# A change to a kernel

A Trainium2 kernel in raw Bass. Each change is traced through the code before it is run; then its result is given, and at the end why.

## The inputs

From the reference program:

~~~python
kernel_name = 'mk_flamingo_gated_d1_seqx_r4_0a0707'
~~~

The reference program's inputs, by name, type and shape:

~~~text
x: float32 [4, 1024, 256]
ctx_768: float32 [4, 154, 192]
mask_BxS2_bk0: bool [4, 154]
g_xattn: float32 [1]
g_ffn: float32 [1]
L0_xattn_W_q: float32 [256, 512]
L0_xattn_W_k: float32 [192, 512]
L0_xattn_W_v: float32 [192, 512]
L0_xattn_W_o: float32 [512, 256]
L0_xattn_b_o: float32 [256]
L0_ffn_gate_w: float32 [32, 256]
L0_ffn_e_bias: float32 [32]
L0_ffn_up_w: float32 [32, 128, 256]
L0_ffn_down_w: float32 [32, 256, 128]
L0_ffn_shared_up_w: float32 [512, 256]
L0_ffn_shared_down_w: float32 [256, 512]
~~~

## The kernel

This version passes the check below. Parts that the changes do not touch are left out, as marked.

~~~python
from contextlib import ExitStack
import concourse.bass as bass
from concourse import mybir
F32 = mybir.dt.float32
BF16 = mybir.dt.bfloat16
I32 = mybir.dt.int32
U32 = mybir.dt.uint32
U8 = mybir.dt.uint8
ALU = mybir.AluOpType
ACT = mybir.ActivationFunctionType
AX_X = mybir.AxisListType.X
P = 128
EPS = 1e-5
BIG = 3.0e38
RSQRT_MAGIC = 1597463007.0
ROUTED_SCALE = 2.5
N_TOK, D = 4096, 256
NB, J = 4, 154
NH, DH, INNER = 8, 64, 512
KC, MC = D // P, INNER // P
NE, NG, GE, TOPG, TOPK = 32, 8, 4, 4, 6
NT = N_TOK // P
TB = 4
NBLK = NT // TB
JP = 160
NCH = NH * JP // P
N_WIN = 8
BANK_H = (3, 2, 3)
BANK_0 = (0, 3, 5)
HALVES = ((0, 4), (1, 5), (2, 6), (3, 7))
REGION = N_TOK + P
N_TILES = 224
N_PAIRS = N_TILES // 2
DUMMY = NE * REGION
WIN = P + J + P
V_SIZE = N_WIN * P
V_AT = NT * D
K_AT = V_AT + NB * V_SIZE
PROB_AT = K_AT + MC * NB * J
Q_AT = PROB_AT + NCH * P
ATT_AT = Q_AT + MC * P
TAIL = NE * 512
RING_BANKS = (0, 1, 2, 3, 4, 5, 7)
FIRST_Q = 11
HEAD_ORDER = ((0, 0), (1, 1), (0, 1), (1, 2), (2, 2), (3, 3), (2, 3), (3, 4), (4, 5), (5, 6), (4, 6), (5, 7), (6, 7),
              (7, 8), (6, 8), (7, 9))
# ... lines 47 to 53 stand in the diff
ROW_0 = DUMMY - TOPK * N_TOK
EARLY, EARLY_PAIRS, XT_EARLY = 8, 8, 6
SEG_END = (EARLY, EARLY, 12, 16, 20, 24, 28, 30, 31, NT)
NSEG = len(SEG_END)
NTAB = -(-NSEG // 4)
C_ALL = C_UP + 4 * NTAB
TABLES = [(4 * a, min(4, NSEG - 4 * a) * NE) for a in range(NTAB)]
DONE = [-(-((TOPK * P * t + NE * (P - 1)) // P) // 2) for t in SEG_END[:-1]]
assert (TOPK * P * EARLY - NE * (P - 1)) // P >= 2 * EARLY_PAIRS
PART_READY = {0: DONE[1], 8: DONE[2], 12: DONE[3], 16: DONE[4], 20: DONE[5], 24: DONE[6]}
PART_LOAD = {DONE[1] + 5 + 12 * t // 5: t for t in range(24)}
PART_LOAD.update({DONE[6] + 5 + 2 * i: 24 + i for i in range(4)})
STORED = sum(p + 13 < N_PAIRS for p in PART_LOAD)
N_EARLY, N_LAST = len(PART_LOAD), NT - SEG_END[6]
ROWS_T, UP, DOWN = 1, 3, 5
LATE = [(i, s) for i in range(FULL, NBLK) for s in range(8) if i >= GAP or s >= 4][:-TB]
SHARED_STEP = {1 + 27 * k // 7: task for k, task in enumerate(LATE)}
def flamingo_block(nc, x, ctx_t, mask, g_xattn, g_ffn, w_q, w_k, w_v, w_o, b_o, gate_t, e_bias,
                   w_sh, w_moe, consts, out):
    x_tiles = x.rearrange("(t p) d -> p t d", p=P)
    out_tiles = out.rearrange("(t p) d -> t p d", p=P)
    rows = nc.dram_tensor("routed_rows", [DUMMY + NE * P + P, ROW], F32, kind="Internal").ap()
    parts = nc.dram_tensor("token_parts", [TOPK * N_TOK + N_TILES * P, D], F32, kind="Internal").ap()
    part_tiles = parts[0:TOPK * N_TOK, :].rearrange("(t p k) d -> t p (k d)", p=P, k=TOPK)
    with ExitStack() as ctx:
        def sb(name, shape, dt):
            return ctx.enter_context(nc.sbuf_tensor(name, shape, dt))
# ... lines 81 to 83 left out
        x_all = sb("x_all", [P, NT, D], F32)
        big = sb("big", [P, TAIL + 4 * TB * P + TB * ROW + 432], F32)
        x_in = big[:, 0:V_AT].rearrange("p (t d) -> p t d", t=NT)
        v_all = [big[:, V_AT + b * V_SIZE:V_AT + (b + 1) * V_SIZE] for b in range(NB)]
# ... lines 88 to 95 left out
        cst = sb("cst", [P, C_ALL], F32)
        ident = cst[:, C_EYE:C_EYE + P]
        iota_e = cst[:, C_IOTA:C_IOTA + NE]
        base_e = cst[:, C_BASE:C_BASE + NE]
        iota_t = cst[:, C_TILE:C_TILE + N_TILES]
        bias_e = sb("bias_e", [P, NE], F32)
        bias_o = sb("bias_o", [P, D], F32)
        gates = sb("gates", [P, 2], F32)
        tanh_g = sb("tanh_g", [P, 2], F32)
        tri_bf = sb("tri_bf", [P, P], BF16)
        ones_bf = sb("ones_bf", [P, P], BF16)
        pad_row = sb("pad_row", [P, ROW], F32)
        st1 = sb("st1", [P, 4, 6], F32)
        mv1 = sb("mv1", [P, NT, 2], F32)
        rstd1 = sb("rstd1", [P, NT], F32)
        nwt = sb("nwt", [P, 3, NT], F32)
        st2 = sb("st2", [P, 6], F32)
        mask_bf = sb("mask_bf", [P, NB, J], BF16)
        mv2 = sb("mv2", [P, 2 * TB, 2], F32)
        rstd2 = sb("rstd2", [P, TB], F32)
        x_n1 = sb("x_n1", [P, 2, D], F32)
        x1t = sb("x1t", [P, KC, P], F32)
        x_n2 = sb("x_n2", [P, 8, ROW], F32)
        mid = sb("mid", [P, 12 * ROW + 2 * 1024], F32)
        ring = mid[:, 0:12 * ROW].rearrange("p (r j d) -> p r j d", r=6, j=2)
        hid = sb("hid", [P, 2, 4, TB * P], F32)
        h_late = hid[:, 1, :, :]
        h_odd = big[:, TAIL:TAIL + 4 * TB * P].rearrange("p (s n) -> p s n", s=4)
        h_shared = [h_late, h_odd] * 3 + [h_late, h_late]
        x_n2b = big[:, TAIL + 4 * TB * P:TAIL + 4 * TB * P + TB * ROW].rearrange("p (t d) -> p t d", t=TB)
        hid_0 = hid[:, 0, :, :].rearrange("p s n -> p (s n)")
        att = sb("att", [P, 3 * NCH * P], F32)
        prob = [att[:, 0:NCH * P], att[:, NCH * P:2 * NCH * P], big[:, PROB_AT:Q_AT]]
# ... lines 129 to 136 stand in the diff
        sums = big[:, 0:N_LAST * TOPK * D].rearrange("p (r k d) -> p r k d", r=N_LAST, k=TOPK)
        parts_sb = [a.rearrange("p (k d) -> p k d", k=TOPK) for a in (
            big[:, TAIL:TAIL + TOPK * D], big[:, TAIL + TOPK * D:TAIL + 2 * TOPK * D],
            x_n2[:, :, :].rearrange("p t d -> p (t d)")[:, 0:TOPK * D])]
        nmax = sb("nmax", [P, 2, NH], F32)
        esum = sb("esum", [P, 2, NH], F32)
        rsum = sb("rsum", [P, 2, NH], F32)
        exp_t = sb("exp_t", [P, P], F32)
        score = sb("score", [P, TB, NE], F32)
        biased = sb("biased", [P, TB, NE], F32)
        mx = sb("mx", [P, TB, 16], F32)
        mn = sb("mn", [P, TB, 16], F32)
        grp = sb("grp", [P, 4, TB, NG], F32)
        best = sb("best", [P, TB, 8], F32)
        group_2 = sb("group_2", [P, TB, 12], F32)
# ... lines 152 to 168 stand in the diff
        run_d = sb("run_d", [P, NE], F32)
        run_h = sb("run_h", [P, NE], F32)
# ... lines 171 to 189 stand in the diff
        skip = sb("skip", [P, NTAB], F32)
        row_i = sb("row_i", [1, N_TILES], I32)
        exp_i = sb("exp_i", [1, N_TILES], I32)
        end_i = sb("end_i", [1, NE], I32)
        flat = hid[:, :, :, :].rearrange("p a s n -> p (a s n)")
        wk, wv, wq, wo = [flat[:, i * 1024:(i + 1) * 1024].rearrange("p (c n) -> p c n", c=n)
                          for i, n in enumerate((2, 2, KC, MC))]
        ctx_w = mid[:, 0:2 * NB * WIN].rearrange("p (c b w) -> p c b w", c=2, b=NB)
        s_x = [sem(f"x_loaded_{i}") for i in range(4)]
        s_wk = sem("key_weights_loaded")
        s_wv = sem("value_weights_loaded")
        s_ctx = [sem(f"context_loaded_{i}") for i in range(2)]
        s_wq = sem("query_output_weights_loaded")
        s_const = sem("constants_loaded")
        s_mrow = sem("mask_row_loaded")
        s_sh = sem("shared_weights_loaded")
        s_we = [sem(f"expert_weights_loaded_{i}") for i in range(3)]
        s_clr = sem("buffers_cleared")
        s_ready = sem("constants_ready")
        s_tanh = sem("tanh_ready")
        s_mask = sem("mask_row_ready")
# ... lines 211 to 246 left out
        s_sel = sem("selection_ready")
        s_rk = sem("rank_psum")
        s_rkr = sem("rank_taken")
        s_slot = sem("slots_ready")
# ... lines 251 to 265 left out
        s_pick = sem("row_weights_ready")
# ... lines 267 to 274 left out
        def normed_blk(b):
            return norm_sets[b % 3 if b < NBLK - 1 else 3]
        def normed(t):
            return normed_blk(t // TB)[:, t % TB, :]
        def xt(p):
            return xt_early[p % 2] if p < XT_EARLY else xt_late[:, p % 2, :]
        block = ctx.enter_context(nc.Block())
        def map_groups():
            for b in range(0, NB, 2):
# ... lines 284 to 292 left out
        def _(sp):
# ... lines 294 to 301 left out
            sp.dma_start(rows[DUMMY:DUMMY + NE * P, :].rearrange("(t p) d -> p t d", p=P),
                         pad_row[:].unsqueeze(1).broadcast_to([P, NE, ROW])).then_inc(s_zf, 16)
# ... lines 304 to 310 left out
            regs = [[sp.alloc_register(f"sp_row_{i}_{j}") for j in range(4)] for i in range(4)]
            for q in range(NE // 4):
                sp.load(regs[q % 4], end_i[0:1, 4 * q:4 * q + 4])
                for j in range(4):
                    at = sp.snap(regs[q % 4][j], min_val=0, max_val=DUMMY)
                    sp.dma_start(rows[bass.ds(at, P), :], pad_row[:]).then_inc(s_zf, 16)
# ... lines 317 to 320 left out
            def load_rows(p):
                if p % 2 == 0:
                    sp.load(regs[p // 2 % 4], row_i[0:1, 2 * p:2 * p + 4])
                if p >= 6:
                    sp.wait_ge(s_step, ROWS_T + p - 6)
                    sp.wait_ge(s_pick, (p - 6) // 2 + 1)
                for j in range(2):
                    at = sp.snap(regs[p // 2 % 4][p % 2 * 2 + j], min_val=0, max_val=DUMMY + NE * P)
                    sp.dma_start(ring[:, p % 6, j, :], rows[bass.ds(at, P), :]).then_inc(s_ld[p % 6], 16)
# ... lines 330 to 352 left out
        def _(pool):
            for c in range(2):
                nc.gpsimd.memset(ctx_w[:, c, :, 0:P], 0.0)
                nc.gpsimd.memset(ctx_w[:, c, :, P + J:WIN], 0.0)
            for r in range(3):
                nc.gpsimd.memset(prob[r].rearrange("p (h j) -> p h j", h=NH)[:, :, J:JP], 0.0)
            nc.gpsimd.memset(pad_row[:], 0.0)
            for r in range(3):
                nc.gpsimd.memset(norm_sets[r][:, :, R_BASE:ROW], 0.0)
# ... lines 362 to 373 left out
            def normalise(T):
                pool.wait_ge(s_rs, T + 1)
                p3 = prob[T % 3].rearrange("p (h j) -> p h j", h=NH)[:, :, 0:J]
                nc.gpsimd.tensor_tensor(p3, p3, rsum[:, T % 2, :].unsqueeze(2).broadcast_to([P, NH, J]),
                                        ALU.mult).then_inc(s_pn, 1)
# ... lines 379 to 386 left out
            def scatter(i):
                t, k = i // TOPK, i % TOPK
                if t % TB == 0 and k == 0:
                    pool.wait_ge(s_slot, t // TB + 1)
                nc.gpsimd.indirect_dma_start(
                    rows, bass.IndirectOffsetOnAxis(ap=slots[:, t, k:k + 1], axis=0), normed(t), None
# ... lines 393 to 408 left out
            for p in range(N_PAIRS):
                pool.wait_ge(s_ey[p % 2], p // 2 + 1)
                pool.wait_ge(s_step, min(DOWN + p + 1, N_PAIRS + 4))
                for j in range(2):
                    nc.gpsimd.indirect_dma_start(
                        parts, bass.IndirectOffsetOnAxis(ap=place[:, p // 2 % 8, p % 2 * 2 + j:p % 2 * 2 + j + 1], axis=0),
                        y_sb[p % 8][:, j * D:(j + 1) * D], None,
                        bounds_check=bound, oob_is_err=False).then_inc(s_ys[p % 8], 16)
        @block.scalar
        def _(act):
            A = nc.scalar
            for b in range(0, NB, 2):
                for c in range(2):
                    act.dma_start(ctx_w[:, c, b:b + 2, P:P + J],
                                  ctx_t[:, c, b * J:(b + 2) * J].rearrange("p (b j) -> p b j", b=2)).then_inc(s_ctx[b // 2], 16)
            act.dma_start(gates[:, 0:1], g_xattn.partition_broadcast(P)).then_inc(s_const, 16)
            act.dma_start(gates[:, 1:2], g_ffn.partition_broadcast(P)).then_inc(s_const, 16)
            act.dma_start(cst[:], consts).then_inc(s_const, 16)
# ... lines 427 to 429 left out
            act.dma_start(mask_u8, mask.rearrange("b j -> (b j)").partition_broadcast(P)).then_inc(s_mrow, 16)
            act.wait_ge(s_const, 16 * 6)
            A.activation(tanh_g[:], gates[:], ACT.Tanh).then_inc(s_tanh, 1)
# ... lines 433 to 439 left out
            for g, (kind, b, n) in enumerate(groups):
# ... lines 441 to 448 left out
                if g == 8:
                    act.wait_ge(s_wq, 32)
                    A.activation(wo, wo, ACT.Copy, scale=tanh_g[:, 0:1]).then_inc(s_wos, 1)
                if kind == "k":
                    A.activation(k_all[:, n, 2 * b * J:2 * (b + 1) * J], ps[:, bank, 0:2 * J], ACT.Copy,
                                 scale=DH ** -0.5).then_inc(s_ma, 1)
                else:
                    A.activation(v_all[b][:, 512 * n:512 * n + 512], ps[:, bank, :], ACT.Copy).then_inc(s_ma, 1)
            def exps(T, q):
# ... lines 458 to 460 left out
                for i in range(BANK_H[q]):
                    h = BANK_0[q] + i
                    ins = A.activation(prob[T % 3][:, h * JP:h * JP + J], ps[:, q, i * J:(i + 1) * J], ACT.Exp,
                                       bias=nmax[:, T % 2, h:h + 1], accum_out=esum[:, T % 2, h:h + 1])
                ins.then_inc(s_exp, 1)
            def normalise(T):
                act.wait_ge(s_rs, T + 1)
                for h in range(NH):
                    p1 = prob[T % 3][:, h * JP:h * JP + J]
                    ins = A.activation(p1, p1, ACT.Copy, scale=rsum[:, T % 2, h:h + 1])
# ... lines 471 to 503 left out
            def logits_exp(b):
# ... lines 505 to 507 left out
                A.activation(exp_t[:], ps[:, 5, 0:P], ACT.Exp, scale=-1.0).then_inc(s_le, 1)
# ... lines 509 to 543 left out
                act.wait_ge(s_step, ROWS_T + p)
                if p == XT_EARLY:
                    act.wait_ge(s_sca[1], 16 * 24 * 3)
                A.activation(xt(p), ps[:, p % 2, :], ACT.Copy).then_inc(s_xts, 1)
            regs = [[act.alloc_register(f"act_exp_{i}_{j}") for j in range(4)] for i in range(2)]
            def copy_up(p):
                if p == 0:
                    act.wait_ge(s_row, 1)
                    for i in range(3):
                        act.wait_ge(s_we[i], 16)
                if p % 2 == 0:
                    act.load(regs[p // 2 % 2], exp_i[0:1, 2 * p:2 * p + 4])
                for j in range(2):
                    e = act.snap(regs[p // 2 % 2][p % 2 * 2 + j], min_val=0, max_val=NE - 1)
                    ins = A.activation(w_up[p % 2][:, j, :], w_exp[:, bass.ds(e, 1), 0:256].rearrange("p a n -> p (a n)"), ACT.Copy)
                ins.then_inc(s_ewu, 1)
            def save_out(p):
                act.wait_ge(s_step, DOWN + p)
                act.wait_ge(s_pick, p // 2 + 1)
                if p == 6:
                    act.wait_ge(s_sca[1], 16 * 24 * 2)
                if p >= 8:
# ... lines 566 to 572 stand in the diff
                    for i in range(8):
                        act.wait_ge(s_ys[i], 32 * -(-(PART_READY[t] - i) // 8))
                if t == 0:
                    act.wait_ge(s_dn2, 4)
                if t >= 3:
                    act.wait_ge(s_fin, t - 2)
                act.dma_start(parts_sb[t % 3].rearrange("p k d -> p (k d)"), part_tiles[t]).then_inc(s_pl[t % 3], 16)
            for p in range(2):
                save_rows_t(p)
                copy_up(p)
            for p in range(N_PAIRS + 2):
                if p + 2 < N_PAIRS:
                    save_rows_t(p + 2)
                    copy_up(p + 2)
                if p >= 2 and p % 2 == 0:
                    save_out(p - 2)
                if p in SHARED_STEP and SHARED_STEP[p][1] < 4:
                    hidden_late(*SHARED_STEP[p])
                if p in PART_LOAD:
                    load_parts(PART_LOAD[p])
            for t in range(NT - N_LAST, NT):
# ... lines 594 to 596 left out
        def _(dve):
            V = nc.vector
            def newton(var, y, a, half, tmp):
                V.tensor_scalar(a, var, EPS, None, ALU.add)
                V.tensor_scalar(half, var, EPS, -0.5, ALU.add, ALU.mult)
                dve.drain()
                V.tensor_scalar(tmp.bitcast(I32), a.bitcast(I32), 1, None, ALU.logical_shift_right)
                dve.drain()
                V.tensor_scalar(y.bitcast(I32), tmp.bitcast(I32), -1.0, RSQRT_MAGIC, ALU.mult, ALU.add)
                dve.drain()
                for _ in range(3):
                    V.tensor_tensor(a, y, y, ALU.mult)
                    dve.drain()
                    V.tensor_tensor(a, a, half, ALU.mult)
                    dve.drain()
                    V.scalar_tensor_tensor(y, a, 1.5, y, ALU.add, ALU.mult)
                    dve.drain()
# ... lines 614 to 616 left out
            V.tensor_scalar(mask_bf[:].rearrange("p b j -> p (b j)"), mask_u8, -1.0, BIG / DH, ALU.add, ALU.mult).then_inc(s_mask, 1)
            V.tensor_copy(tri_bf[:], cst[:, C_TRI:C_TRI + P])
            V.tensor_scalar(bias_o[:], bias_o[:], tanh_g[:, 0:1], None, ALU.mult)
            dve.wait_ge(s_clr, 1)
            V.memset(pad_row[:, R_BASE:R_BASE + 1], 1.0).then_inc(s_ready, 1)
# ... lines 622 to 628 left out
            def norm_in_scale(a, b):
                dve.drain()
                n = slice(a, b)
                newton(mv1[:, n, 1], rstd1[:, n], nwt[:, 0, n], nwt[:, 1, n], nwt[:, 2, n])
            def norm_in(T):
                if T >= 2:
                    dve.wait_ge(s_hx, T - 1)
                V.tensor_scalar(x_n1[:, T % 2, :], x_in[:, T, :], mv1[:, T, 0:1], rstd1[:, T:T + 1],
                                ALU.subtract, ALU.mult).then_inc(s_xn1, 1)
            for g, (kind, b, n) in enumerate(groups):
# ... lines 639 to 642 left out
                if kind == "k":
                    V.tensor_scalar(k_all[:, n, 2 * b * J:2 * (b + 1) * J], ps[:, bank, 0:2 * J], DH ** -0.5, None,
                                    ALU.mult).then_inc(s_mv, 1)
# ... lines 646 to 656 left out
                    norm_in_scale(4, 8)
            def maxima(T, q):
                if q == 0:
                    dve.wait_ge(s_sc, T + 1)
                h, n = BANK_0[q], BANK_H[q]
                V.tensor_reduce(nmax[:, T % 2, h:h + n], ps[:, q, 0:n * J].rearrange("p (a j) -> p a j", a=n),
                                op=ALU.max, axis=AX_X, negate=True).then_inc(s_max, 1)
            def invert(T):
                dve.wait_ge(s_exp, 3 * T + 3)
                V.reciprocal(rsum[:, T % 2, :], esum[:, T % 2, :]).then_inc(s_rs, 1)
            def normalise(T):
                p3 = prob[T % 3].rearrange("p (h j) -> p h j", h=NH)[:, :, 0:J]
                V.tensor_tensor(p3, p3, rsum[:, T % 2, :].unsqueeze(2).broadcast_to([P, NH, J]), ALU.mult).then_inc(s_pnv, 1)
            def residual(T):
                dve.wait_ge(s_av, T + 1)
                dve.wait_ge(s_xb, T + 1)
                V.tensor_tensor(x_all[:, T, :], ps[:, 7, 0:D], x_all[:, T, :], ALU.add).then_inc(s_x1, 1)
                dve.drain()
                V.bn_stats(st2[:], x_all[:, T, :])
                dve.drain()
                V.bn_aggr(mv2[:, T % (2 * TB), :], st2[:])
# ... lines 678 to 720 stand in the diff
                for i in range(TB):
                    T = TB * b + i
                    V.tensor_scalar(normed(T)[:, 0:D], x_all[:, T, :], mv[:, i, 0:1], rstd2[:, i:i + 1],
                                    ALU.subtract, ALU.mult).then_inc(s_xn2, 1)
            def add_shared(i, h):
                dve.wait_ge(s_dn, 2 * i + h + 1)
                x2 = x_all[:, TB * i + 2 * h:TB * i + 2 * h + 2, :].rearrange("p t d -> p (t d)")
                V.scalar_tensor_tensor(x2, ps[:, 6 + h, :], tanh_g[:, 1:2], x2, ALU.mult, ALU.add).then_inc(s_acc, 1)
            def add_late(t):
                dve.wait_ge(s_dn2, t - TB * FULL + 1)
                V.scalar_tensor_tensor(x_all[:, t, :], ps[:, 5, t % 2 * D:(t % 2 + 1) * D], tanh_g[:, 1:2], x_all[:, t, :],
                                       ALU.mult, ALU.add).then_inc(s_acc2, 1)
            first, other, low, chosen = [grp[:, i, :, :] for i in range(4)]
            def router_groups(b):
                dve.wait_ge(s_lt, b + 1)
                V.tensor_scalar(score[:].rearrange("p t e -> p (t e)"), ps[:, 5, 0:P], 1.0, None, ALU.add)
                dve.drain()
                V.reciprocal(score[:], score[:])
                dve.drain()
                V.tensor_tensor(biased[:], score[:], bias_e[:].unsqueeze(1).broadcast_to([P, TB, NE]), ALU.add)
                dve.drain()
# ... lines 742 to 752 left out
            def router_select(b):
                for i in range(TB):
                    V.max(best[:, i, :], group_2[:, i, :])
                dve.drain()
                V.memset(best[:, :, TOPG:8], -BIG)
                dve.drain()
                for i in range(TB):
                    V.match_replace(group_r[:, i, :], best[:, i, :], group_2[:, i, :], -2.0e38)
                dve.drain()
                V.tensor_tensor(chosen, group_r[:, :, 0:NG], group_2[:, :, 0:NG], ALU.not_equal)
                dve.drain()
                V.tensor_tensor(masked[:, :, 0:NE].rearrange("p t (g e) -> p t g e", g=NG),
                                biased[:].rearrange("p t (g e) -> p t g e", g=NG),
                                chosen.unsqueeze(3).broadcast_to([P, TB, NG, GE]), ALU.mult)
                dve.drain()
                V.tensor_scalar(masked[:, :, 0:NE], masked[:, :, 0:NE], 0.0, None, ALU.add)
                dve.drain()
                for i in range(TB):
                    V.max(best[:, i, :], masked[:, i, :])
                dve.drain()
                V.memset(best[:, :, TOPK:8], -BIG)
                dve.drain()
                for i in range(TB):
                    V.match_replace(masked_r[:, i, :], best[:, i, :], masked[:, i, :], -2.0e38)
# ... lines 777 to 782 stand in the diff
                V.tensor_reduce(run_d[:], sel[:].rearrange("p t e -> p e t"), op=ALU.add, axis=AX_X)
# ... lines 784 to 796 stand in the diff
                    V.tensor_tensor(run[:, seg * NE:(seg + 1) * NE], live, sel[:, 3, :], ALU.subtract)
                if TB * b + 2 in SEG_END:
                    seg = SEG_END.index(TB * b + 2) + 1
                    V.tensor_tensor(run[:, seg * NE:(seg + 1) * NE], live, run_h[:], ALU.subtract)
                if TB * (b + 1) in SEG_END[:-1]:
                    seg = SEG_END.index(TB * (b + 1)) + 1
# ... lines 803 to 830 stand in the diff
                        maxima(T, q)
                if T - 1 in DVE_NORM:
                    dve.drain()
                    normalise(T - 1)
                if T < 6:
                    stats(8 + 4 * T)
                    stats(10 + 4 * T)
                if T == 2:
                    norm_in_scale(8, 20)
                if T == 5:
                    norm_in_scale(20, NT)
                if T >= 3:
                    residual(T - 3)
                if T + 2 < NT:
                    norm_in(T + 2)
                if T % 4 == 1 and T >= 9:
                    router_slots((T - 9) // 4)
                if T == NT + 2:
                    V.memset(x_n2c[:, :, R_BASE:ROW], 0.0)
                if T % 4 == 2 and T >= 6:
                    norm_out((T - 6) // 4)
                if T % 4 == 3 and T >= 7:
                    router_groups((T - 7) // 4)
                if T % 4 == 0 and T >= 8:
                    router_select((T - 8) // 4)
                if T < NT:
                    invert(T)
            add_shared(0, 0)
            add_shared(0, 1)
            router_groups(7)
# ... lines 861 to 867 stand in the diff
            V.tensor_tensor(tiles_i, ps[:, 4, 0:4 * NTAB], cst[:, C_UP:C_UP + 4 * NTAB], ALU.add)
            dve.drain()
            V.tensor_scalar(tiles_i, tiles_i, 7, None, ALU.logical_shift_right)
            dve.drain()
            V.tensor_copy(tiles_c.rearrange("p s a n -> p (s a n)"), tiles_i)
            dve.drain()
            V.tensor_tensor(tiles_bf[:], tiles_c[:, 0, :, :], tiles_c[:, 1, :, :], ALU.subtract)
            V.tensor_tensor(tiles_f, tiles_c[:, 0, :, :], tiles_c[:, 1, :, :], ALU.subtract).then_inc(s_til, 1)
            V.tensor_scalar(spill, iota_t, float(P), cst[:, C_PAD:C_PAD + 1], ALU.mult, ALU.add)
            dve.drain()
            V.tensor_scalar(tile_key[:], spill, float(ROW_0 + 1 - TOPK * N_TOK), None, ALU.add)
            dve.wait_ge(s_cum, 1)
            V.tensor_copy(cum[:], ps[:, 4, 64:64 + 2 * NTAB:2])
            dve.drain()
            V.tensor_tensor(excl[:], cum[:], tiles_f[:, :, 0], ALU.subtract)
            V.tensor_tensor(skip[:], tiles_c[:, 0, :, 0], cum[:], ALU.subtract)
            dve.drain()
            for a, (_, n) in enumerate(TABLES):
                V.tensor_scalar(skip_m[0:n, a * P:(a + 1) * P], skip[0:n, a:a + 1].broadcast_to([n, P]), float(P),
                                cst[0:n, C_SEG:C_SEG + 1], ALU.mult, ALU.add)
                V.tensor_scalar(inside[0:n, a, 0:N_TILES], cst[0:n, C_TILE:C_TILE + N_TILES], excl[0:n, a:a + 1], None, ALU.is_ge)
            dve.drain()
            for a, (_, n) in enumerate(TABLES):
                V.scalar_tensor_tensor(inside[0:n, a, 0:N_TILES], cst[0:n, C_TILE:C_TILE + N_TILES], cum[0:n, a:a + 1],
                                       inside[0:n, a, 0:N_TILES], ALU.is_lt, ALU.mult).then_inc(s_pst, 1)
            dve.wait_ge(s_tab, 1)
            V.tensor_tensor(tile_key[:], tile_key[:], ps[:, 5, 0:N_TILES], ALU.add)
            V.tensor_copy(exp_i[:], ps[0:1, 5, 256:256 + N_TILES])
            dve.drain()
# ... lines 897 to 903 stand in the diff
                        dve.wait_ge(s_ys[p % 8], 32 * (p // 8 - 1))
                r = ring[:, 2 * q % 6:2 * q % 6 + 2, :, :].rearrange("p a j d -> p (a j) d")
                V.tensor_tensor(is_e[:], r[:, :, R_ID:R_ID + TOPK], tile_key[:, 4 * q:4 * q + 4].unsqueeze(2).broadcast_to([P, 4, TOPK]),
# ... lines 907 to 918 stand in the diff
                V.tensor_scalar(r, h, 0.0, None, ALU.max)
                dve.drain()
                V.scalar_tensor_tensor(h_t[:, p % 2, :], h, 0.0, r, ALU.max, ALU.mult).then_inc(s_eht, 1)
            def save_out(p):
                dve.wait_ge(s_step, DOWN + p)
                if p == 7:
# ... lines 925 to 931 stand in the diff
            def add_parts(t, step):
                g = parts_sb[t % 3]
                if step == 0:
                    dve.wait_ge(s_pl[t % 3], 16 * (t // 3 + 1))
                    V.tensor_tensor(g[:, 0:3, :], g[:, 0:3, :], g[:, 3:6, :], ALU.add)
                elif step == 1:
                    V.tensor_tensor(g[:, 0, :], g[:, 0, :], g[:, 1, :], ALU.add)
                    V.tensor_tensor(x_all[:, t, :], x_all[:, t, :], g[:, 2, :], ALU.add)
                else:
                    V.tensor_tensor(x_all[:, t, :], x_all[:, t, :], g[:, 0, :], ALU.add).then_inc(s_fin, 1)
            for p in range(N_PAIRS + 2):
                if p < N_PAIRS:
                    relu_square(p)
                if p >= 3 and p % 2:
                    save_out(p - 2)
                if p % 2 == 0 and p < N_PAIRS:
                    pick_rows(p // 2)
                if p in SHARED_STEP and SHARED_STEP[p][1] >= 4:
                    add_late(TB * SHARED_STEP[p][0] + SHARED_STEP[p][1] - 4)
                for step in (2, 1, 0):
                    if p - 3 - step in PART_LOAD:
# ... lines 953 to 962 left out
            for t in range(NT - N_LAST, NT):
# ... lines 964 to 970 left out
                V.tensor_tensor(x_all[:, t, :], ps[:, t % 4, 0:D], x_all[:, t, :], ALU.add).then_inc(s_fin, 1)
        @block.tensor
        def _(pe):
# ... lines 974 to 976 left out
            def normed_1_t(T):
# ... lines 978 to 982 left out
                for c in range(KC):
                    ins = nc.tensor.transpose(ps[:, 6, c * P:(c + 1) * P], x_n1[:, T % 2, c * P:(c + 1) * P], ident)
# ... lines 985 to 992 left out
            for g, (kind, b, n) in enumerate(groups):
# ... lines 994 to 996 left out
                if kind == "k":
                    if n == 0:
                        pe.wait_ge(s_ctx[b], 32)
                    for c in range(2):
                        ins = M(ps[:, bank, 0:2 * J], wk[:, c, n * P:(n + 1) * P], ctx_w[:, c, 2 * b:2 * b + 2, P:P + J],
# ... lines 1002 to 1025 left out
            def mask_row(b, q):
                r = slice(0, DH) if q == 0 else slice(DH, 2 * DH)
                return M(ps[:, q, 0:BANK_H[q] * J].rearrange("p (h j) -> p h j", j=J), ones_bf[r, :],
                         mask_bf[r, b:b + 1, :].broadcast_to([DH, BANK_H[q], J]), start=True, stop=False,
                         skip_group_check=True)
            def head(b, m, half):
                h = HALVES[m][half]
                q = 0 if h < BANK_0[1] else 1 if h < BANK_0[2] else 2
                r = slice(half * DH, (half + 1) * DH)
                at = (h - BANK_0[q]) * J
                return M(ps[:, q, at:at + J], q_t[r, m, :], k_all[r, m, b * J:(b + 1) * J], start=False, stop=True,
                         skip_group_check=True)
            def scores(T):
                b = T // (NT // NB)
# ... lines 1040 to 1073 left out
            def heads_out(T):
                b = T // (NT // NB)
                if T >= 1:
                    pe.wait_ge(s_x1, T)
                for i, (h, c) in enumerate(HEAD_ORDER):
# ... lines 1079 to 1081 left out
                    ins = M(ps[h % 2 * DH:(h % 2 + 1) * DH, 7, h // 2 * P:(h // 2 + 1) * P], v_all[b][:, at:at + DH],
                            prob_t[:, c * P:(c + 1) * P], start=c * P <= h * JP, stop=(c + 1) * P >= h * JP + J,
# ... lines 1084 to 1086 left out
            def attn_out(T):
# ... lines 1088 to 1090 left out
                for m in range(MC):
                    ins = M(ps[:, 7, 0:D], att_t[:, m * P:(m + 1) * P], wo[:, m, :], start=m == 0, stop=m == MC - 1,
# ... lines 1093 to 1117 left out
            def ranks(b):
                pe.wait_ge(s_sel, b + 1)
                if b >= 1:
                    pe.wait_ge(s_slot, b)
                o = ps[:, 5, 0:P].rearrange("p (t e) -> p t e", t=TB)
                M(o, tri_bf[:], sel[:], start=True, stop=False, skip_group_check=True)
                M(o, ones_bf[:], live.unsqueeze(1).broadcast_to([P, TB, NE]), start=False, stop=False, skip_group_check=True)
                for i in range(TB - 1):
                    ins = M(o[:, i + 1:TB, :], ones_bf[:], sel[:, i:i + 1, :].broadcast_to([P, TB - 1 - i, NE]),
# ... lines 1127 to 1141 left out
            def down(i, h):
# ... lines 1143 to 1148 left out
                for t in (2 * h, 2 * h + 1):
                    for s in range(4):
                        ins = M(ps[:, 6 + h, t % 2 * D:(t % 2 + 1) * D], h_shared[i][:, s, t * P:(t + 1) * P], down_sh[:, s, :],
# ... lines 1152 to 1160 left out
            def down_late(t):
# ... lines 1162 to 1166 left out
                for s in range(4):
                    ins = M(ps[:, 5, t % 2 * D:(t % 2 + 1) * D], h[:, s, t % TB * P:(t % TB + 1) * P], down_sh[:, s, :],
# ... lines 1169 to 1216 left out
            pe.wait_ge(s_slot, NBLK)
            for a, (s, n) in enumerate(TABLES):
                for i in range(2):
                    at = 2 * (i * NTAB + a)
# ... lines 1221 to 1225 left out
            for a, (_, n) in enumerate(TABLES):
# ... lines 1227 to 1229 left out
                ins = M(ps[0:n, 4, at:at + 2], cst[0:n, C_CUM:C_CUM + n], tiles_f[0:n, a, :], start=a == 0, stop=True,
# ... lines 1231 to 1234 left out
            for a, (_, n) in enumerate(TABLES):
                pe.wait_ge(s_pst, a + 1)
                M(ps[:, 5, 0:N_TILES], skip_m[0:n, a * P:(a + 1) * P], inside[0:n, a, 0:N_TILES], start=a == 0,
                  stop=a == NTAB - 1, skip_group_check=True)
            for a, (_, n) in enumerate(TABLES):
                ins = M(ps[0:2, 5, 256:256 + N_TILES], cst[0:n, C_EXP:C_EXP + 2], inside[0:n, a, 0:N_TILES], start=a == 0,
                        stop=a == NTAB - 1, skip_group_check=True)
# ... lines 1242 to 1249 left out
            regs = [[pe.alloc_register(f"pe_exp_{i}_{j}") for j in range(4)] for i in range(2)]
# ... lines 1251 to 1259 left out
            def expert(p, j):
                return pe.snap(regs[p // 2 % 2][p % 2 * 2 + j], min_val=0, max_val=NE - 1)
            def expert_up(p):
                pe.wait_ge(s_xts, p + 1)
                pe.wait_ge(s_ewu, p + 1)
                for j in range(2):
                    for c in range(KC):
                        ins = M(ps[:, 2 + p % 2, j * P:(j + 1) * P], w_up[p % 2][:, j, c * P:(c + 1) * P],
# ... lines 1268 to 1270 left out
            def expert_down(p):
                if p % 2 == 0:
                    pe.load(regs[p // 2 % 2], exp_i[0:1, 2 * p:2 * p + 4])
# ... lines 1274 to 1278 left out
                for j in range(2):
                    e = expert(p, j)
                    ins = M(ps[:, 6 + p % 2, j * D:(j + 1) * D], h_t[:, p % 2, j * P:(j + 1) * P],
                            w_exp[:, bass.ds(e, 1), 256:512].rearrange("p a n -> p (a n)"),
# ... lines 1283 to 1302 left out
            for t in range(N_LAST):
                pe.wait_ge(s_pl2[t], 16)
                for k in range(2, TOPK):
                    ins = M(ps[:, t, 0:D], ident, sums[:, t, k, :], start=k == 2, stop=k == TOPK - 1)
# ... lines 1307 to 1309 left out
def kernel(x, ctx_768, mask_BxS2_bk0, g_xattn, g_ffn, L0_xattn_W_q, L0_xattn_W_k, L0_xattn_W_v, L0_xattn_W_o,
# ... lines 1311 to 1330 left out
    sdn = np.asarray(L0_ffn_shared_down_w).reshape(D, 4, P).transpose(2, 1, 0).reshape(P, -1)
# ... lines 1332 to 1343 left out
    consts[NE:2 * NE, C_UP + 2 * NTAB:C_UP + 2 * NTAB + 2] = 0
    consts[:, C_DST:C_UP] = (np.arange(P)[:, None, None] * TOPK + np.arange(TB)[:, None] * P * TOPK + np.arange(TOPK)).reshape(P, -1)
    arrays = {
        "x": x.reshape(-1, D),
        "ctx_t": by_rows(np.asarray(ctx_768).transpose(2, 0, 1).reshape(-1, NB * J), 2),
# ... lines 1349 to 1354 left out
        "w_sh": np.concatenate([sup, sdn], axis=1),
        "w_moe": np.concatenate([ups, downs], axis=2),
# ... lines 1357 to 1368 left out
~~~

## The check

Each version is built for the chip and then run in the instruction-level simulator with its race detector on. The run must end, and the outputs must be finite and agree with the reference within bounds. A version can fail by a data race, a semaphore race, a deadlock, NaN or inf, wrong values, a read of memory that it has not written, or a refusal by the build. The simulator fills memory that was never written with NaN and refuses most reads of bytes that still belong to an earlier tile.

## Change 1, to the kernel above

~~~diff
--- before.py
+++ after.py
@@ -47,7 +47,7 @@
 C_EYE, C_IOTA, C_BASE, C_TRI, C_CUM, C_TILE, C_EXP, C_SEG, C_PAD, C_DST = 0, 128, 160, 192, 320, 448, 672, 673, 674, 675
 C_UP = C_DST + TB * TOPK
 PAUSE = 320
-R_ID, R_W, R_TO, R_BASE, ROW = D, D + TOPK, D + 2 * TOPK, D + 3 * TOPK, D + 3 * TOPK + 2
+R_ID, R_W, R_TO, R_BASE, ROW = D, D + TOPK, D + TOPK + NE, D + 2 * TOPK + NE, D + 2 * TOPK + NE + 2
 GAP, FULL = 5, 3
 DVE_NORM = tuple(t for t in range(10, NT) if t % 4 in (2, 3))
 ACT_NORM = tuple(t for t in range(10, NT) if t % 4 in (0, 1))
@@ -129,8 +129,8 @@
         x_n2c = att[:, 0:TB * ROW].rearrange("p (t d) -> p t d", t=TB)
         prob_t = att[:, 2 * NCH * P:3 * NCH * P]
         xt_late = att[:, 0:1024].rearrange("p (r n) -> p r n", r=2)
-        h_t = att[:, 1616:2128].rearrange("p (r n) -> p r n", r=2)
-        w_up = [att[:, i:i + 512].rearrange("p (j n) -> p j n", j=2) for i in (1104, 2128)]
+        h_t = att[:, 1720:2232].rearrange("p (r n) -> p r n", r=2)
+        w_up = [att[:, i:i + 512].rearrange("p (j n) -> p j n", j=2) for i in (1208, 2232)]
         x2t = [a.rearrange("p (c n) -> p c n", c=KC) for a in (
             hid_0[:, 0:1024], hid_0[:, 1024:2048], mid[:, 0:1024], mid[:, 1024:2048], mid[:, 2048:3072],
             mid[:, 12 * ROW:12 * ROW + 1024], mid[:, 12 * ROW + 1024:12 * ROW + 2048], att[:, 2816:3840])]
@@ -152,17 +152,16 @@
         group_r = sb("group_r", [P, TB, 12], F32)
         masked = sb("masked", [P, TB, NE + 2], F32)
         masked_r = sb("masked_r", [P, TB, NE + 2], F32)
-        hot = sb("hot", [P, TB, TOPK, NE], F32)
-        picked = sb("picked", [P, TB, TOPK, NE], F32)
-        relu = [hot[:, :, :, :].rearrange("p t k e -> p (t k e)")[:, 0:256], x_n1[:, 0, :]]
-        xt_early = [picked[:, :, :, :].rearrange("p t k e -> p (t k e)")[:, 0:512],
-                    hot[:, :, :, :].rearrange("p t k e -> p (t k e)")[:, 256:768]]
+        scratch = [sb(f"scratch_{i}", [P, n], F32) for i, n in enumerate((768, 512))]
+        relu = [scratch[0][:, 0:256], x_n1[:, 0, :]]
+        xt_early = [scratch[1][:, 0:512],
+                    scratch[0][:, 256:768]]
         y_sb = [hid_0[:, i * 512:(i + 1) * 512] for i in range(4)] + [
-            hot[:, :, :, :].rearrange("p t k e -> p (t k e)")[:, 256:768],
-            picked[:, :, :, :].rearrange("p t k e -> p (t k e)")[:, 0:512],
+            scratch[0][:, 256:768],
+            scratch[1][:, 0:512],
             x_n2[:, :, :].rearrange("p t d -> p (t d)")[:, TOPK * D:TOPK * D + 512],
             big[:, TAIL + 2 * TOPK * D:TAIL + 2 * TOPK * D + 512]]
-        mask_u8 = picked[:, :, :, :].rearrange("p t k e -> p (t k e)")[:, 0:NB * J // 4].bitcast(U8)
+        mask_u8 = scratch[1][:, 0:NB * J // 4].bitcast(U8)
         sel = sb("sel", [P, TB, NE], BF16)
         run = sb("run", [P, (NSEG + 1) * NE], BF16)
         live = run[:, NSEG * NE:(NSEG + 1) * NE]
@@ -171,19 +170,19 @@
         total = sb("total", [P, TB], F32)
         key = sb("key", [P, TB, NE], F32)
         slots = sb("slots", [P, NT, TOPK], U32)
-        weight = sb("weight", [P, TB, TOPK], F32)
         tile_key = sb("tile_key", [P, N_TILES], F32)
         to_spill = sb("to_spill", [P, 4], F32)
         is_e = sb("is_e", [P, 4, TOPK], F32)
-        pick = sb("pick", [P, 4, 2, TOPK], F32)
-        pair_w = sb("pair_w", [P, 8, 4, 2], F32)
+        pick = sb("pick", [P, 4, TOPK], F32)
+        picked_to = sb("picked_to", [P, 4], F32)
+        pair_w = sb("pair_w", [P, 8, 4], F32)
         place = sb("place", [P, 8, 4], U32)
         tiles_i = x_n1[:, 0, 0:4 * NTAB].bitcast(I32)
         tiles_f = x_n1[:, 0, 16:16 + 2 * NTAB].rearrange("p (a n) -> p a n", a=NTAB)
         spill = x_n1[:, 1, 0:N_TILES]
         tiles_c = x1t[:, 0, 0:4 * NTAB].rearrange("p (s a n) -> p s a n", s=2, a=NTAB)
         inside = att[:, 1536:1536 + NTAB * 256].rearrange("p (a n) -> p a n", a=NTAB)
-        skip_m = sb("skip_m", [P, NTAB * P], F32)
+        skip_m = scratch[0][:, 0:NTAB * P]
         tiles_bf = sb("tiles_bf", [P, NTAB, 2], BF16)
         cum = sb("cum", [P, NTAB], F32)
         excl = sb("excl", [P, NTAB], F32)
@@ -566,7 +565,7 @@
                     act.wait_ge(s_ys[p % 8], 32 * (p // 8))
                 for j in range(2):
                     ins = A.activation(y_sb[p % 8][:, j * D:(j + 1) * D], ps[:, 6, j * D:(j + 1) * D], ACT.Copy,
-                                       scale=pair_w[:, p // 2 % 8, j, 0:1])
+                                       scale=pair_w[:, p // 2 % 8, j:j + 1])
                 ins.then_inc(s_ey[0], 1)
             def load_parts(t):
                 if t in PART_READY:
@@ -678,43 +677,8 @@
             def norm_out(b):
                 mv, y = mv2[:, b % 2 * TB:(b % 2 + 1) * TB, :], rstd2[:]
                 a, half, tmp = [nwt[:, i, 0:TB] for i in range(3)]
-                r, w = normed_blk(max(b - 1, 0)), weight[:]
-                dve.drain()
-                V.tensor_scalar(a, mv[:, :, 1], EPS, None, ALU.add)
-                V.tensor_scalar(half, mv[:, :, 1], EPS, -0.5, ALU.add, ALU.mult)
-                if b >= 1:
-                    V.tensor_reduce(w, picked[:], op=ALU.add, axis=AX_X)
-                    V.tensor_scalar(r[:, :, R_TO:R_TO + TOPK], cst[:, C_DST:C_DST + TB * TOPK].rearrange("p (t k) -> p t k", t=TB),
-                                    float(TB * (b - 1) * P * TOPK), None, ALU.add)
-                dve.drain()
-                V.tensor_scalar(tmp.bitcast(I32), a.bitcast(I32), 1, None, ALU.logical_shift_right)
-                if b >= 1:
-                    V.tensor_reduce(total[:], w, op=ALU.add, axis=AX_X)
-                dve.drain()
-                V.tensor_scalar(y.bitcast(I32), tmp.bitcast(I32), -1.0, RSQRT_MAGIC, ALU.mult, ALU.add)
-                if b >= 1:
-                    V.tensor_scalar(total[:], total[:], 1e-20, None, ALU.add)
-                dve.drain()
-                V.tensor_tensor(a, y, y, ALU.mult)
-                if b >= 1:
-                    V.reciprocal(total[:], total[:])
-                dve.drain()
-                V.tensor_tensor(a, a, half, ALU.mult)
-                if b >= 1:
-                    V.tensor_scalar(total[:], total[:], tanh_g[:, 1:2], ROUTED_SCALE, ALU.mult, ALU.mult)
-                dve.drain()
-                V.scalar_tensor_tensor(y, a, 1.5, y, ALU.add, ALU.mult)
-                if b >= 1:
-                    V.tensor_tensor(r[:, :, R_W:R_W + TOPK], w, total[:].unsqueeze(2).broadcast_to([P, TB, TOPK]),
-                                    ALU.mult).then_inc(s_slot, 1)
-                dve.drain()
-                for _ in range(2):
-                    V.tensor_tensor(a, y, y, ALU.mult)
-                    dve.drain()
-                    V.tensor_tensor(a, a, half, ALU.mult)
-                    dve.drain()
-                    V.scalar_tensor_tensor(y, a, 1.5, y, ALU.add, ALU.mult)
-                    dve.drain()
+                dve.drain()
+                newton(mv[:, :, 1], y, a, half, tmp)
                 if 3 <= b < NBLK - 1:
                     dve.wait_ge(s_x2p, b - 2)
                     dve.wait_ge(s_sca[b % 3], 16 * 24 * (b // 3))
@@ -777,6 +741,13 @@
                 dve.drain()
                 V.tensor_tensor(sel[:], masked_r[:, :, 0:NE], masked[:, :, 0:NE], ALU.not_equal).then_inc(s_sel, 1)
             def router_slots(b):
+                r = normed_blk(b)
+                w = r[:, :, R_W:R_W + NE]
+                V.tensor_tensor(w, score[:], sel[:], ALU.mult)
+                V.tensor_scalar(r[:, :, R_TO:R_TO + TOPK], cst[:, C_DST:C_DST + TB * TOPK].rearrange("p (t k) -> p t k", t=TB),
+                                float(TB * b * P * TOPK), None, ALU.add)
+                dve.drain()
+                V.tensor_reduce(total[:], w, op=ALU.add, axis=AX_X)
                 dve.wait_ge(s_rk, b + 1)
                 V.tensor_tensor(key[:], ps[:, 5, 0:P].rearrange("p (t e) -> p t e", t=TB),
                                 base_e.unsqueeze(1).broadcast_to([P, TB, NE]), ALU.add).then_inc(s_rkr, 1)
@@ -784,13 +755,16 @@
                 if TB * b + 2 in SEG_END:
                     V.tensor_tensor(run_h[:], sel[:, 2, :], sel[:, 3, :], ALU.add)
                 dve.drain()
+                V.tensor_scalar(total[:], total[:], 1e-20, None, ALU.add)
                 V.tensor_tensor(key[:], key[:], sel[:], ALU.mult)
                 V.tensor_tensor(live, live, run_d[:], ALU.add)
                 dve.drain()
+                V.reciprocal(total[:], total[:])
                 for i in range(TB):
                     V.max(best[:, i, :], key[:, i, :])
                 dve.drain()
-                V.tensor_copy(normed_blk(b)[:, :, R_ID:R_ID + TOPK], best[:, :, 0:TOPK])
+                V.tensor_scalar(total[:], total[:], tanh_g[:, 1:2], ROUTED_SCALE, ALU.mult, ALU.mult)
+                V.tensor_copy(r[:, :, R_ID:R_ID + TOPK], best[:, :, 0:TOPK])
                 V.tensor_scalar(slots[:, TB * b:TB * b + TB, :], best[:, :, 0:TOPK], -1.0, None, ALU.add)
                 if TB * b + 3 in SEG_END:
                     seg = SEG_END.index(TB * b + 3) + 1
@@ -803,28 +777,8 @@
                     V.tensor_copy(run[:, seg * NE:(seg + 1) * NE], live)
                     if TB * (b + 1) == EARLY:
                         V.tensor_copy(run[:, (seg + 1) * NE:(seg + 2) * NE], live)
-                V.tensor_tensor(hot[:], key[:].unsqueeze(2).broadcast_to([P, TB, TOPK, NE]),
-                                best[:, :, 0:TOPK].unsqueeze(3).broadcast_to([P, TB, TOPK, NE]), ALU.is_equal)
-                dve.drain()
-                V.tensor_tensor(picked[:], hot[:], score[:].unsqueeze(2).broadcast_to([P, TB, TOPK, NE]), ALU.mult)
-                dve.drain()
-            def router_weights(b):
-                r = normed_blk(b)
-                w = weight[:]
-                V.tensor_reduce(w, picked[:], op=ALU.add, axis=AX_X)
-                V.tensor_scalar(r[:, :, R_TO:R_TO + TOPK], cst[:, C_DST:C_DST + TB * TOPK].rearrange("p (t k) -> p t k", t=TB),
-                                float(TB * b * P * TOPK), None, ALU.add)
-                dve.drain()
-                V.tensor_reduce(total[:], w, op=ALU.add, axis=AX_X)
-                dve.drain()
-                V.tensor_scalar(total[:], total[:], 1e-20, None, ALU.add)
-                dve.drain()
-                V.reciprocal(total[:], total[:])
-                dve.drain()
-                V.tensor_scalar(total[:], total[:], tanh_g[:, 1:2], ROUTED_SCALE, ALU.mult, ALU.mult)
-                dve.drain()
-                V.tensor_tensor(r[:, :, R_W:R_W + TOPK], w, total[:].unsqueeze(2).broadcast_to([P, TB, TOPK]),
-                                ALU.mult).then_inc(s_slot, 1)
+                dve.drain()
+                V.tensor_tensor(w, w, total[:].unsqueeze(2).broadcast_to([P, TB, NE]), ALU.mult).then_inc(s_slot, 1)
             for T in range(NT + 3):
                 if T < NT:
                     for q in range(3):
@@ -861,7 +815,6 @@
             router_select(7)
             add_shared(1, 0)
             router_slots(7)
-            router_weights(7)
             add_shared(1, 1)
             dve.wait_ge(s_cnt, 1)
             V.scalar_tensor_tensor(end_i[:], ps[0:1, 4, 32:32 + NE], -1.0, base_e[0:1, :], ALU.add, ALU.add).then_inc(s_end, 1)
@@ -897,7 +850,9 @@
             V.tensor_scalar(row_i[:], tile_key[0:1, :], -1.0, None, ALU.add).then_inc(s_row, 1)
             add_shared(2, 0)
             add_shared(2, 1)
+            regs = [[dve.alloc_register(f"dve_exp_{i}_{j}") for j in range(4)] for i in range(2)]
             def pick_rows(q):
+                dve.load(regs[q % 2], exp_i[0:1, 4 * q:4 * q + 4])
                 for p in (2 * q, 2 * q + 1):
                     dve.wait_ge(s_ld[p % 6], 32 * (p // 6 + 1))
                     if q >= 8:
@@ -907,12 +862,14 @@
                                 ALU.is_equal)
                 V.tensor_tensor(to_spill[:], r[:, :, R_BASE], spill[:, 4 * q:4 * q + 4], ALU.mult)
                 dve.drain()
-                V.tensor_tensor(pick[:], r[:, :, R_W:R_W + 2 * TOPK].rearrange("p a (c k) -> p a c k", c=2),
-                                is_e[:].unsqueeze(2).broadcast_to([P, 4, 2, TOPK]), ALU.mult)
-                dve.drain()
-                V.tensor_reduce(pair_w[:, q % 8, :, :], pick[:], op=ALU.add, axis=AX_X)
-                dve.drain()
-                V.tensor_tensor(place[:, q % 8, :], pair_w[:, q % 8, :, 1], to_spill[:], ALU.add).then_inc(s_pick, 1)
+                V.tensor_tensor(pick[:], r[:, :, R_TO:R_TO + TOPK], is_e[:], ALU.mult)
+                for j in range(4):
+                    e = dve.snap(regs[q % 2][j], min_val=0, max_val=NE - 1)
+                    V.tensor_copy(pair_w[:, q % 8, j:j + 1], r[:, j, R_W:R_W + NE][:, bass.ds(e, 1)])
+                dve.drain()
+                V.tensor_reduce(picked_to[:], pick[:], op=ALU.add, axis=AX_X)
+                dve.drain()
+                V.tensor_tensor(place[:, q % 8, :], picked_to[:], to_spill[:], ALU.add).then_inc(s_pick, 1)
             def relu_square(p):
                 dve.wait_ge(s_step, UP + p)
                 h, r = ps[:, 2 + p % 2, 0:256], relu[p % 2]
@@ -925,7 +882,7 @@
                     dve.wait_ge(s_sca[2], 16 * 24 * 2)
                 if p >= 8:
                     dve.wait_ge(s_ys[p % 8], 32 * (p // 8))
-                w = pair_w[:, p // 2 % 8, 2:4, 0]
+                w = pair_w[:, p // 2 % 8, 2:4]
                 V.tensor_tensor(y_sb[p % 8].rearrange("p (j d) -> p j d", j=2),
                                 ps[:, 7, :].rearrange("p (j d) -> p j d", j=2),
                                 w.unsqueeze(2).broadcast_to([P, 2, D]), ALU.mult).then_inc(s_ey[1], 1)
~~~

### Trace

1. The hunks, in order.
- Row constants: R_ID=256, R_W=262, R_TO=268→294, R_BASE=274→300, ROW=276→302. This resizes `big`, `x_n2`, `mid`, `pad_row` and DRAM `rows`.
- `h_t` and `w_up` move inside `att`.
- `hot`/`picked` become `scratch[0]` (768) and `scratch[1]` (512), and `skip_m` becomes `scratch[0][:, 0:384]`. `weight` goes, `picked_to` is new, and `pick` and `pair_w` shrink.
- ACT `save_out` takes `pair_w[..., j:j+1]` as its scale.
- `norm_out` loses the weight work for block b-1 and its `s_slot` increment.
- `router_slots` gains `w = score*sel`, the R_TO fill, the total chain and the `s_slot` increment.
- `router_weights` and its call go.
- `pick_rows` loads registers from `exp_i` and copies the weight at column `R_W+e`. DVE `save_out` follows.

2. Space. Growth in floats is `big` 104, `x_n2` 208, `mid` 312, `pad_row` 26 and `picked_to` 4, or 654. Savings are `hot`+`picked` 1536-1280=256, `weight` 24, `pick` 24, `pair_w` 32 and `skip_m` 384, or 720. The net is -66 floats, so the total does not grow.

3. Does the longer row run into a neighbour inside `att`? `x_n2c` is 0:1208. `w_up[0]` is 1208:1720, `h_t` 1720:2232, `w_up[1]` 2232:2744, and the last `x2t` starts at 2816. These are disjoint. `inside` is 1536:2304 and overlaps `w_up` and `h_t`. However, `copy_up(0)` waits `s_row`, which follows `dve.wait_ge(s_tab, 1)`, after the table matmuls. `prob[1]` starts at 1280, past `x_n2c`. This closes.

4. `big` and `mid`. `x_n2b` is 18432:19640, and `big` ends at 20072. `y_sb[7]` is 19456:19968 and overlaps `x_n2b`; the DVE `save_out` wait on `s_sca[2]` at p=7 covers the scatters that read it. In `mid`, the ring takes 3624 and `ctx_w` takes 2*4*410=3280, below the `x2t` pieces at 3624. In `x_n2` (2416 floats), parts use 0:1536 and `y_sb[6]` uses 1536:2048. All fit.

5. Can `skip_m` in `scratch[0]` be overwritten while PE reads it? The other users are `relu[0]` (0:256), `xt_early[1]` and `y_sb[4]` (256:768). All need loaded expert rows, hence `row_i`, which DVE writes after `s_tab`. The Trainium skill states that matmuls complete in program order, so the semaphore on the last table matmul covers the `skip_m` reads. `mask_u8` in `scratch[1]` is consumed long before `xt_early[0]`. This closes.

6. `s_slot` count. Before: `norm_out(1..7)` gave 7 and `router_weights(7)` gave 1. After: `router_slots(0..7)` gives 8. PE's `pe.wait_ge(s_slot, NBLK)` needs 8. Each increment now comes earlier, after `key` has read bank 5 and `live` is updated, with drains between. `slots` and R_ID are written before the last `dve.drain()`, so the scatter sees them. There is no deadlock.

7. Is the destination set free in `router_slots(b)`? `norm_out(b)` ran three iterations earlier and waited `s_sca[b % 3]` for b=3..6, so the earlier scatters are done. For b=7 the set is `x_n2c`. PE transposes read columns 0:D, while the new writes start at 256.

8. The total chain: `w` written, drain, reduce, drain, `+1e-20`, drain, reciprocal, drain, scale, drain, multiply. Every link has a drain. In `norm_out`, `newton` performs the same three iterations as the removed code.

9. `pick_rows`. `exp_i` was written and drained before the table's `row_i`, so the DVE register load sees it. For q=55 the slice is 220:224, which fits. A row in expert e's region has its weight at column e. Pad rows hold zeros in the weight columns, so a dummy tile picks 0 whatever e is. The is_e match survives only for the destination. `pair_w` copies are followed by drains before the `s_pick` increment, and `picked_to` has a drain on each side. Values agree.

10. First read of `sel` in `router_slots`. The old first read, `key*sel` or `run_d`, came after `dve.wait_ge(s_rk, b + 1)`. PE's `ranks` waits `s_sel` before producing that, so completion of the `sel` write was ordered by semaphore. The new `V.tensor_tensor(w, score[:], sel[:], ALU.mult)` stands before that wait. Does a drain lie between? `router_select` ends with the `sel` write and `.then_inc(s_sel, 1)`, with no drain after it.

11. Loop trips. For b=0, select runs at T=8 and slots at T=9. At T=9 `residual(6)` runs first and contains `dve.drain()`. For b=3 (T=20, 21), `residual(18)` does so. For b=6 (T=32, 33), `residual(30)` does so. These are ordered.

12. The tail, b=7: `router_select(7)`, `add_shared(1, 0)`, `router_slots(7)`. `add_shared` is printed whole: a wait on `s_dn` for 3, then one `scalar_tensor_tensor` on `x_all`. It has no drain. The new multiply then reads `sel` with no wait on `s_sel` or `s_rk`. Only `s_dn` could order it, and only if PE issues `down(1, 0)` after `ranks(7)`. The PE lines 1169 to 1216 that fix this are left out. The DVE sequence places `add_shared(1, 0)` ahead of the `s_rk` wait, which suggests that PE runs `down(1, 0)` first, but this remains open.

13. Does one intervening instruction save it? The Trainium skill says the per-op DRAIN does not make a same-engine read-after-write safe. It also reports that one intervening DVE op removed the stale read on silicon. That is a measured effect, not a wait the detector can count. The kernel itself drains before `normalise(T-1)`, although three `maxima` follow `invert`, which points to intervening ops not being accepted as order.

14. `score` at the tail: written in `router_groups(7)`, with drains after it there and in `router_select(7)`. It closes. The old code read `sel` at this spot only behind `s_rk`, so the exposure is new.

15. Weighing. Layout, counts, register reads and weight semantics close. The remaining fault is the read of `sel` in `router_slots(7)`, after an undrained write by the same engine. It is possible rather than proven because PE's order is unseen. The forecast is that the race detector stops on that read as a data race.

Verdict before the run: it fails with a data race (chance of passing: 38 in 100).

### Result

The version failed with a data race.

~~~text
RaceCondition: Single-core race (core 0)
READ(sel) without proper synchronization with prior op WRITE(sel) which is DVE instruction #917, but this READ is only synchronized with DVE instructions through #916.
Prior Instruction I-9034 : DVE TensorTensor out=[dt.bfloat16@sel_set:[[128, 128], [1, 128]]] in=[dt.float32@masked_r_set:[[136, 128], [34, 4], [1, 32]], dt.float32@masked_set:[[136, 128], [34, 4], [1, 32]]] op=AluOpType.not_equal  update:S[selection_ready]++1
Current Instruction I-9037 : DVE TensorTensor out=[dt.float32@att_set+262:[[3840, 128], [302, 4], [1, 32]]] in=[dt.float32@score_set:[[128, 128], [1, 128]], dt.bfloat16@sel_set:[[128, 128], [1, 128]]] op=AluOpType.mult 
~~~

## Trying a fix

Step 12 found it. The message's WRITE is `router_select`'s last `sel` write, I-9034, DVE #917. The READ is `router_slots`'s first multiply, I-9037, synchronized only through #916. A drain directly before that multiply covers every call; add_shared(1, 0) supplies none.

~~~diff
--- before.py
+++ after.py
@@ -744,4 +744,5 @@
                 r = normed_blk(b)
                 w = r[:, :, R_W:R_W + NE]
+                dve.drain()
                 V.tensor_tensor(w, score[:], sel[:], ALU.mult)
                 V.tensor_scalar(r[:, :, R_TO:R_TO + TOPK], cst[:, C_DST:C_DST + TB * TOPK].rearrange("p (t k) -> p t k", t=TB),
~~~

The drain completes instruction #917 before the multiply reads `sel`, in the tail as in the loop. It needs no semaphore, so no count changes and no deadlock can arise; no tile grows. The risk is a second fault in code the run had not reached: the DVE register loads from `exp_i`, the dynamic column copy into `pair_w`, or `skip_m` in `scratch[0]`. Their printed order holds, so a pass is likely. Chance of passing: 85 in 100.

The patched version passed the check.

The pass confirms that the drain orders the `sel` read, and that the register loads, the column copy and `skip_m` stand in the simulator; the patched version was not run on a chip. It cures the fault and keeps the whole change. In the loop the `residual` drain already ordered `sel`, so there the new drain is not needed for that read. A drain between `add_shared(1, 0)` and `router_slots(7)` would also do.

## Why change 1 failed

The rule, given by the message and by the kernel's own drains: a DVE read of bytes that an earlier DVE instruction wrote needs between them a drain, or a wait on a semaphore whose count is reached only after that write. The `s_dn` wait in `add_shared(1, 0)` stands between them and is not such a wait.

Before the change, the first reads of `sel` stood after the `s_rk` wait, and `ranks` waits on `s_sel` before it feeds that semaphore; the line with its increment is left out, so that link is inferred from the names and from the earlier version's pass. That chain protected block 7 as well.

On a chip the harm is unclear: the Trainium skill says its per-op DRAIN does not make such a read safe, yet one intervening DVE op removed the stale read when measured, and `add_shared` supplies one.

The trace in hindsight. The forecast was right. Steps 10 to 12 decided it: the read moved ahead of the `s_rk` wait, the `residual` drains cover blocks 0 to 6, and the tail has none. Step 13 rightly refused the intervening instruction as order for the detector.

Step 12 left open, on left-out PE lines, whether `s_dn` orders the write; the message settles that it does not.

To carry over. When a change moves a read ahead of a semaphore wait in a DVE routine, check every call site, the tail calls after the main loop above all, for a drain between the last write and that read, or a wait that can pass only after that write.
